# A change to a kernel

A Trainium2 kernel in Tile. Each change is traced through the code before it is run; then its result is given, and at the end why.

## The inputs

From the reference program:

~~~python
kernel_name = 'mk_macaron_d1_jaxref_r8_2f255a'
_drawn_inputs = setup_inputs
def setup_inputs(seed: int=0):
    np.random.seed(seed)
    _w = jnp.asarray
    def _L0_attn_setup():
        import jax, jax.numpy as jnp
        import numpy as np
        D_INNER = 256
        D_STATE = 16
        key = jax.random.key(seed)
        k1, k2 = jax.random.split(key)
        B, L = (4, 256)
        x = jax.random.normal(k1, (B, L, D_INNER), dtype=jnp.float32)
        A_init = jnp.arange(1, D_STATE + 1, dtype=jnp.float32)
        A_log = jnp.log(jnp.broadcast_to(A_init[None, :], (D_INNER, D_STATE)))
        D = jnp.ones((D_INNER,), dtype=jnp.float32)
        fan_in = D_INNER
        bound = 1.0 / np.sqrt(fan_in)
        W_xproj = jax.random.uniform(k2, (D_INNER + 2 * D_STATE, D_INNER), minval=-bound, maxval=bound, dtype=jnp.float32)
        return {'x': x, 'A_log': A_log, 'D': D, 'W_xproj': W_xproj}
    _L0_attn_in = _L0_attn_setup()
    def _L0_ffn_setup():
        import jax, jax.numpy as jnp
        import numpy as np
        E, TOPK, H, I, NSH = (8, 2, 256, 640, 2)
        B, S = (2, 128)
        key = jax.random.key(seed)
        ks = jax.random.split(key, 8)
        sc = 0.02
        return {'x': jax.random.normal(ks[0], (B, S, H), dtype=jnp.float32), 'w_router': jax.random.normal(ks[1], (E, H), dtype=jnp.float32), 'wg': jax.random.normal(ks[2], (E, I, H), dtype=jnp.float32) * sc, 'wu': jax.random.normal(ks[3], (E, I, H), dtype=jnp.float32) * sc, 'wd': jax.random.normal(ks[4], (E, H, I), dtype=jnp.float32) * sc, 'sg': jax.random.normal(ks[5], (NSH, I, H), dtype=jnp.float32) * sc, 'su': jax.random.normal(ks[6], (NSH, I, H), dtype=jnp.float32) * sc, 'sd': jax.random.normal(ks[7], (NSH, H, I), dtype=jnp.float32) * sc}
    _L0_ffn_in = _L0_ffn_setup()
    _d = {'L0_attn_x': _L0_attn_in['x'], 'L0_attn_A_log': _L0_attn_in['A_log'], 'L0_attn_D': _L0_attn_in['D'], 'L0_attn_W_xproj': _L0_attn_in['W_xproj'], 'L0_ffn_w_router': _L0_ffn_in['w_router'], 'L0_ffn_wg': _L0_ffn_in['wg'], 'L0_ffn_wu': _L0_ffn_in['wu'], 'L0_ffn_wd': _L0_ffn_in['wd'], 'L0_ffn_sg': _L0_ffn_in['sg'], 'L0_ffn_su': _L0_ffn_in['su'], 'L0_ffn_sd': _L0_ffn_in['sd']}
    _x0 = _d['L0_attn_x']
    _d['L0_attn_x'] = jax.random.normal(jax.random.fold_in(jax.random.key(seed), 1), (4, 256, 256), dtype=_x0.dtype)
    del _x0
    return _d
def setup_inputs(seed=0):
    import zlib
    import numpy as np
    out = dict(_drawn_inputs(seed))
    spreads = {'L0_attn_D': (1.0, 0.2)}
    factors = {'L0_ffn_w_router': 4.585, 'L0_ffn_wg': 3.966, 'L0_ffn_wu': 3.882, 'L0_ffn_wd': 3.939}
    for name, (base, spread) in spreads.items():
        noise = np.random.default_rng([zlib.crc32(name.encode()), seed]).standard_normal(out[name].shape)
        drawn = base * np.exp(spread * noise) if base else spread * noise
        out[name] = jnp.asarray(drawn.astype(out[name].dtype))
    for name, factor in factors.items():
        out[name] = (out[name] * factor).astype(out[name].dtype)
    return out
~~~

## The kernel

This version passes the check below.

~~~python
from contextlib import ExitStack
import concourse.bass as bass
import concourse.tile as tile
from concourse import mybir
from concourse.masks import make_identity
from concourse._compat import with_exitstack
F32 = mybir.dt.float32
F16 = mybir.dt.float16
I32 = mybir.dt.int32
AF = mybir.ActivationFunctionType
ALU = mybir.AluOpType
AX = mybir.AxisListType
PSUM = bass.MemoryType.PSUM
DRAM = bass.MemoryType.DRAM
P = 128
T = 1024
H = 256
E = 8
NSH = 2
I = 640
NI = I // P
G2 = 2 * I
NB = 4
NT = T // P
NS = 16
NBLK = (2 * T) // P + E - 1
ROW = 2 * H
SX = 2.0 ** 11
SW = 2.0 ** 8
SH = 2.0 ** 4
SGU = 1.0 / (SX * SW)
SHU = SH * SGU
SY = 0.5 / (SH * SW)
LMIN = -87.25
PLO = ()
LNACT = ()
BIG = 1.5 * P * 2.0 ** 23
S1N = 3
AHEAD = 4
FRONT = 2
LAG = 2
RGU = 6
DS = 3, (3, 4)
DW = 1, (2, 2)
SB = (2, 3, 1, 1)
HB = 3
BB = 3
NAB = 2
NUSUAL = 20
ALIAS = {"kv": "r_gt", "hotb": "r_eq", "bs": "r_pr", "mp": "r_gt", "nbk": "r_gt"}
CHUNKS = ((0, 256), (512, 256), (1024, 128))
PASSES = ((0, 0), (0, 1), (1, 0))
def _drain(g):
    for _ in g:
        pass
def _interleave(*gens):
    live = [[g, n, 0] for g, n in gens]
    while live:
        best = min(live, key=lambda s: s[2] / s[1])
        try:
            next(best[0])
            best[2] += 1
        except StopIteration:
            live.remove(best)
@with_exitstack
def kernel_body(ctx: ExitStack, tc: tile.TileContext, x, wgu, wd, wr, wx, alog, dvec, out):
    nc = tc.nc
    pool = lambda name, bufs, **kw: ctx.enter_context(tc.tile_pool(name=name, bufs=bufs, **kw))
    cp = pool("const", 1)
    wp = pool("weights", 1)
    xtp = pool("xT", 2)
    sm = pool("small", 2)
    dp = pool("dram", 1, space=DRAM)
    w_s = wp.tile([P, NSH, 3, 2, G2], F16, name="w_s")
    w_r = wp.tile([P, E, 3, 2, G2], F16, name="w_r")
    xa = cp.tile([P, NT, H], F32, name="xa")
    x_t = x.rearrange("b (t p) h -> p (b t) h", p=P)
    out_r = out.rearrange("b l h -> (b l) h")
    def region(i):
        return w_s[:, i] if i < NSH else w_r[:, i - NSH]
    def load_expert(i, last):
        e = E + i if i < NSH else i - NSH
        raws = []
        for n, src in enumerate((wgu[e, :, 0], wgu[e, :, 1], wd[e].rearrange("p c h -> p (c h)"))):
            if i == NSH + E - 1:
                for h in (0, I):
                    raw = last.tile([P, I], F32, tag="raw", name=f"raw{n}{h}", bufs=2)
                    nc.sync.dma_start(raw, src[:, h:h + I])
                    raws.append((n, h, I, raw))
            else:
                raw = region(i + 1)[:, n].rearrange("p a c -> p (a c)").bitcast(F32)
                nc.sync.dma_start(raw, src)
                raws.append((n, 0, G2, raw))
        return raws
    def split_expert(i, raws):
        dst = region(i)
        for n, c, w, raw in raws:
            hi, lo = dst[:, n, 0, c:c + w], dst[:, n, 1, c:c + w]
            if (i, n) in PLO:
                nc.scalar.activation(raw, raw, AF.Copy, scale=SW)
                nc.scalar.activation(hi, raw, AF.Copy)
                nc.gpsimd.tensor_tensor(lo, raw, hi, ALU.subtract)
                yield
                continue
            if n == 2 or n == 1 and i >= NSH and i % 2:
                nc.gpsimd.tensor_scalar(hi, raw, SW, 1.0, ALU.mult, ALU.mult)
            else:
                nc.scalar.activation(hi, raw, AF.Copy, scale=SW)
            nc.vector.scalar_tensor_tensor(lo, raw, SW, hi, ALU.mult, ALU.subtract)
            yield
    wr_sb = cp.tile([P, 2, E], F32, name="wr_sb")
    nc.sync.dma_start(xa[:, 0:2], x_t[:, 0:2])
    id32 = cp.tile([P, P], F32, name="id32")
    make_identity(nc, id32)
    id16 = cp.tile([P, P], F16, name="id16")
    nc.vector.tensor_copy(id16, id32)
    mhalf = cp.tile([P, 2], F32, name="mhalf")
    nc.vector.memset(mhalf, -0.5)
    ones16 = cp.tile([P, P], F16, name="ones16")
    nc.vector.memset(ones16, 1.0)
    tri16 = cp.tile([P, P], F16, name="tri16")
    nc.gpsimd.memset(tri16, -1.0)
    nc.gpsimd.affine_select(out=tri16, in_=tri16, compare_op=ALU.is_ge, fill=0.0, base=0,
                            pattern=[[-1, P]], channel_multiplier=1)
    low = cp.tile([P, E, E], F16, name="low")
    nc.gpsimd.memset(low, 0.0)
    nc.gpsimd.affine_select(out=low, in_=low, compare_op=ALU.is_ge, fill=1.0, base=0,
                            pattern=[[-1, E], [1, E]], channel_multiplier=0)
    def iota(shape, pattern, base, mult, name):
        t = cp.tile(shape, F32, name=name)
        nc.gpsimd.iota(t, pattern, base=base, channel_multiplier=mult, allow_small_or_imprecise_dtypes=True)
        return t
    k128 = iota([P, E], [[P, E]], 0, 0, "k128")
    jblk = iota([P, NBLK], [[P, NBLK]], 0, 0, "jblk")
    tok1 = iota([P, 2, NT], [[0, 2], [P, NT]], 1, 1, "tok1")
    dump = iota([P, 1], [[0, 1]], T, 1, "dump")
    row = cp.tile([P, P], F16, name="row")
    nc.gpsimd.iota(row, [[-1, P]], base=0, channel_multiplier=0, allow_small_or_imprecise_dtypes=True)
    chain = cp.tile([P, E * NT], F16, name="chain")
    nc.vector.memset(chain, 1.0)
    nc.vector.memset(chain.rearrange("p (e t) -> p e t", t=NT)[:, :, 0:1], 0.0)
    ones8 = cp.tile([P, E], F32, name="ones8")
    nc.vector.memset(ones8, 1.0)
    vals = cp.tile([P, 2, NT, E], F32, name="vals")
    xs = [dp.tile([T, ROW], F16, name=f"xs{f}") for f in range(2)]
    acc = [dp.tile([T + P, H], F32, name=f"acc{f}") for f in range(2)]
    bc_d = [dp.tile([2 * NS, 256], F32, name=f"bc_d{b}") for b in range(NB)]
    def layernorm(b, tg, scale=1.0):
        xn = sm.tile([P, 2, H], F32, tag="xn", name=f"xn_{tg}{b}", bufs=1)
        st = sm.tile([P, 2, 6], F32, tag="lnst", name=f"lnst_{tg}{b}")
        mv = sm.tile([P, 2, 2], F32, tag="lnmv", name=f"lnmv_{tg}{b}")
        rs = sm.tile([P, 2], F32, tag="lnrs", name=f"lnrs_{tg}{b}")
        for i in range(2):
            nc.vector.bn_stats(st[:, i], xa[:, 2 * b + i])
            nc.vector.bn_aggr(mv[:, i], st[:, i])
        nc.vector.tensor_scalar(rs, mv[:, :, 1], 1e-5, scale ** -2, ALU.add, ALU.mult)
        nc.gpsimd.tensor_tensor(rs, rs, mhalf, ALU.pow)
        if tg in LNACT:
            nb = sm.tile([P, 2], F32, tag="lnnb", name=f"lnnb_{tg}{b}")
            nc.vector.scalar_tensor_tensor(nb, mv[:, :, 0], -1.0, rs, ALU.mult, ALU.mult)
            for i in range(2):
                nc.scalar.activation(xn[:, i], xa[:, 2 * b + i], AF.Identity, bias=nb[:, i:i + 1],
                                     scale=rs[:, i:i + 1])
            return xn
        for i in range(2):
            nc.vector.tensor_scalar(xn[:, i], xa[:, 2 * b + i], mv[:, i, 0:1], rs[:, i:i + 1],
                                    ALU.subtract, ALU.mult)
        return xn
    def transpose32(bank, xn, tg, b):
        pt = bank(f"pt32_{tg}{b}")
        for k in range(2):
            for i in range(2):
                nc.tensor.transpose(pt[:, k * 256 + i * P:k * 256 + (i + 1) * P],
                                    xn[:, i, k * P:(k + 1) * P], id32)
        xnT = sm.tile([P, 2, 256], F32, tag="xnT", name=f"xnT_{tg}{b}")
        nc.scalar.activation(xnT.rearrange("p k l -> p (k l)"), pt, AF.Copy)
        return xnT
    def split_tokens(rows, xn):
        for i in range(2):
            nc.scalar.activation(rows[:, i, 0:H], xn[:, i], AF.Copy)
            nc.gpsimd.tensor_tensor(rows[:, i, H:2 * H], xn[:, i], rows[:, i, 0:H], ALU.subtract)
    def shared_xT(bank, rows, tg, b):
        pt = bank(f"pt16_{tg}{b}", F16, 1024)
        for hl in range(2):
            for k in range(2):
                for i in range(2):
                    o = (hl * 2 + k) * 256 + i * P
                    c = hl * H + k * P
                    nc.tensor.transpose(pt[:, o:o + P], rows[:, i, c:c + P], id16)
        xT = xtp.tile([P, 2, 2, 256], F16, tag="xT", name=f"xT_{tg}{b}")
        nc.scalar.activation(xT.rearrange("p a k l -> p (a k l)"), pt, AF.Copy)
        return xT
    def logits(lg, o, xnT):
        for i in range(2):
            for k in range(2):
                nc.tensor.matmul(lg[:, o + i * E:o + (i + 1) * E], xnT[:, k, i * P:(i + 1) * P], wr_sb[:, k],
                                 start=k == 0, stop=k == 1)
    def routing(rp, f):
        new = lambda shape, s, dt: rp.tile(shape, dt, tag=f"q_{s}", name=f"{s}{f}", bufs=1)
        q = {"cum": new([P, NT, E] if f else [P, E * NT], "cum", F16), "sel": new([P, 2, NT, E], "sel", F16),
             "kk": new([P, 2, NT], "kk", F32), "val": new([P, 2, NT, 3], "val", F16),
             "nrf": new([P, 2, NT], "nrf", F16)}
        if f:
            nc.vector.memset(q["cum"][:, NT - 1], 0.0)
            q["last"] = q["cum"][:, NT - 1]
        else:
            q["last"] = q["cum"].rearrange("p (e t) -> p e t", t=NT)[:, :, NT - 1]
        nc.vector.tensor_copy(q["val"][:, :, :, 0], tok1)
        return q
    def route(rp, bank, lg, q, f, t0, nt):
        nm = lambda s: f"{s}_{f}_{t0}"
        tmp = lambda shape, s, dt=F32: rp.tile(shape, dt, tag=f"r_{s}", name=nm(s), bufs=1)
        N = nt * E
        t1 = t0 + nt
        flat = lambda a: a.rearrange("p t e -> p (t e)")
        ex = tmp([P, N], "ex")
        nc.vector.tensor_scalar(ex, lg[:, :N], LMIN * SX, None, ALU.max)
        nc.scalar.activation(ex, ex, AF.Exp, scale=-1.0 / SX)
        nc.vector.tensor_scalar(ex, ex, 1.0, None, ALU.add)
        sc = vals[:, 1, t0:t1]
        nc.vector.reciprocal(flat(sc), ex)
        full = [P, nt, E, E]
        gt = tmp(full, "gt", F16)
        eq = tmp(full, "eq", F16)
        sj = sc[:, :, None, :].to_broadcast(full)
        se = sc[:, :, :, None].to_broadcast(full)
        nc.vector.tensor_tensor(gt, sj, se, ALU.is_gt)
        nc.vector.tensor_tensor(eq, sj, se, ALU.is_equal)
        nc.vector.tensor_tensor(eq, eq, low[:, None].to_broadcast(full), ALU.mult)
        nc.vector.tensor_tensor(gt, gt, eq, ALU.add)
        rank = tmp([P, nt, E], "rank")
        nc.vector.tensor_reduce(rank, gt, AX.X, ALU.add)
        cum = q["cum"]
        pos = bank(nm("pos"))
        if nt == NT:
            sel16 = tmp([P, N], "sel16", F16)
            nc.vector.tensor_scalar(sel16.rearrange("p (e t) -> p t e", t=NT), rank, 1.5, None, ALU.is_lt)
            nc.vector.tensor_tensor_scan(cum, chain, sel16, 0.0, ALU.mult, ALU.add)
            inc = cum
            out = vals[:, 0].rearrange("p t e -> p e t")
            res = pos[:, :N].rearrange("p (e t) -> p e t", t=NT)
        else:
            sel16 = tmp([P, N], "sel16", F16)
            nc.vector.tensor_scalar(sel16, flat(rank), 1.5, None, ALU.is_lt)
            for i in range(t0, t1):
                nc.vector.tensor_tensor(cum[:, i], cum[:, (i or NT) - 1], sel16[:, (i - t0) * E:(i - t0 + 1) * E],
                                        ALU.add)
            inc = flat(cum[:, t0:t1])
            out = flat(vals[:, 0, t0:t1])
            res = pos[:, :N]
        nc.tensor.matmul(pos[:, :N], tri16, sel16, start=True, stop=False)
        nc.tensor.matmul(pos[:, :N], ones16, inc, start=False, stop=True)
        sel = q["sel"][:, :, t0:t1]
        for a in range(2):
            nc.vector.tensor_scalar(sel[:, a], rank, float(a), None, ALU.is_equal)
        nc.vector.tensor_copy(out, res)
        pr = tmp([P, 2, 2, N], "pr")
        full = [P, 2, 2, N]
        nc.vector.tensor_tensor(
            pr, sel.rearrange("p a t e -> p a (t e)")[:, None].to_broadcast(full),
            vals[:, :, t0:t1].rearrange("p q t e -> p q (t e)")[:, :, None].to_broadcast(full), ALU.mult)
        red = tmp([P, 2, 2, nt], "red")
        nc.vector.tensor_reduce(red.rearrange("p q a t -> p (q a t)"),
                                pr.rearrange("p q a (t e) -> p (q a t) e", e=E), AX.X, ALU.add)
        kr = tmp([P, 2, nt], "kr")
        nrf = q["nrf"][:, :, t0:t1]
        nc.vector.tensor_scalar(kr, red[:, 0], 0.25 - P / 2, BIG, ALU.add, ALU.add)
        nc.vector.scalar_tensor_tensor(nrf, kr, BIG, red[:, 0], ALU.subtract, ALU.subtract)
        nc.vector.tensor_tensor(q["kk"][:, :, t0:t1], red[:, 0], nrf, ALU.add)
        den = tmp([P, nt], "den")
        nc.vector.tensor_tensor(den, red[:, 1, 0], red[:, 1, 1], ALU.add)
        nc.vector.reciprocal(den, den)
        wt = tmp([P, 2, nt], "wt")
        nc.vector.scalar_tensor_tensor(wt, red[:, 1], SX, den[:, None].to_broadcast([P, 2, nt]),
                                       ALU.mult, ALU.mult)
        nc.vector.tensor_copy(q["val"][:, :, t0:t1, 1], wt)
        nc.vector.tensor_tensor(q["val"][:, :, t0:t1, 2], wt, q["val"][:, :, t0:t1, 1], ALU.subtract)
    def finalize(rp, bank, q, f):
        nm = lambda s: f"{s}_{f}"
        new = lambda shape, s, dt=F32: sm.tile(shape, dt, tag=f"z_{s}", name=nm(s), bufs=1)
        tmp = lambda shape, s, dt=F32: rp.tile(shape, dt, tag=ALIAS.get(s, f"z_{s}"), name=nm(s), bufs=1)
        cnt = bank(nm("cnt"))
        nc.tensor.matmul(cnt[:, :E], ones16, q["last"], start=True, stop=True)
        hots = []
        for a in range(2):
            hot = rp.tile([P, NT, P], F16, tag="hh", name=nm(f"hot{a}"), bufs=HB)
            full = [P, NT, P]
            nc.vector.tensor_tensor(hot, row[:, None].to_broadcast(full),
                                    q["nrf"][:, a].unsqueeze(2).to_broadcast(full), ALU.is_equal)
            hots.append(hot)
        nbk = tmp([P, E, E], "nbk")
        nc.vector.tensor_tensor(nbk, cnt[:, :E].unsqueeze(2).to_broadcast([P, E, E]),
                                k128[:, None, :].to_broadcast([P, E, E]), ALU.is_gt)
        nb = tmp([P, E], "nb")
        nc.vector.tensor_reduce(nb, nbk, AX.X, ALU.add)
        end = tmp([P, E], "end")
        nc.vector.tensor_tensor_scan(end, ones8, nb, 0.0, ALU.mult, ALU.add)
        nc.vector.tensor_tensor(nb, end, nb, ALU.subtract)
        bs = tmp([P, 2 * NT, E], "bs")
        nc.vector.tensor_tensor(bs, q["sel"].rearrange("p a t e -> p (a t) e"),
                                nb[:, None].to_broadcast([P, 2 * NT, E]), ALU.mult)
        bk = tmp([P, 2 * NT], "bk")
        nc.vector.tensor_reduce(bk, bs, AX.X, ALU.add)
        nc.vector.scalar_tensor_tensor(bk, bk, float(P), q["kk"].rearrange("p a t -> p (a t)"), ALU.mult, ALU.add)
        hot = tmp([P, 2 * NT, NBLK], "hotb", F16)
        full = [P, 2 * NT, NBLK]
        nc.vector.tensor_tensor(hot, bk.unsqueeze(2).to_broadcast(full), jblk[:, None].to_broadcast(full),
                                ALU.is_equal)
        full = [P, 2 * NT, 3, NBLK]
        kv = tmp(full, "kv", F16)
        nc.vector.tensor_tensor(kv, hot[:, :, None].to_broadcast(full),
                                q["val"].rearrange("p a t c -> p (a t) c").unsqueeze(3).to_broadcast(full),
                                ALU.mult)
        pm = bank(nm("pm"))
        for i in range(2 * NT):
            nc.tensor.matmul(pm[:, :3 * NBLK], hots[i // NT][:, i % NT],
                             kv[:, i].rearrange("p c j -> p (c j)"), start=i == 0, stop=i == 2 * NT - 1)
        le = tmp([1, NBLK, E], "le")
        nc.vector.scalar_tensor_tensor(le, end[0:1, None, :].to_broadcast([1, NBLK, E]), float(P),
                                       jblk[0:1, :, None].to_broadcast([1, NBLK, E]), ALU.mult, ALU.is_le)
        bef = tmp([1, NBLK], "bef")
        nc.vector.tensor_reduce(bef, le, AX.X, ALU.add)
        be = new([1, NBLK], "be", I32)
        nc.vector.tensor_scalar(be, bef, float(E - 1), None, ALU.min)
        mp = tmp([P, 3, NBLK], "mp")
        nc.vector.tensor_copy(mp.rearrange("p c j -> p (c j)"), pm[:, :3 * NBLK])
        src = new([P, NBLK], "src", I32)
        nc.vector.tensor_scalar(src, mp[:, 0], -1.0, 0.0, ALU.add, ALU.max)
        wt = new([P, NBLK], "wt")
        nc.vector.tensor_tensor(wt, mp[:, 1], mp[:, 2], ALU.add)
        nc.vector.tensor_scalar(wt, wt, SY / SX, None, ALU.mult)
        pad = tmp([P, NBLK], "pad")
        nc.vector.tensor_scalar(pad, mp[:, 0], 0.5, dump, ALU.is_lt, ALU.mult)
        dst = new([P, NBLK], "dst", I32)
        nc.vector.tensor_tensor(dst, pad, src, ALU.add)
        used = new([1, 1], "used", I32)
        nc.vector.tensor_copy(used, end[0:1, E - 1:E])
        return be, src, dst, wt, used
    def block_load(rp, bank, plan, f, j):
        xb = rp.tile([P, ROW], F16, tag="xb", name=f"xb_{f}{j}", bufs=4)
        nc.gpsimd.indirect_dma_start(xb, None, xs[f][:, :], bass.IndirectOffsetOnAxis(plan[1][:, j:j + 1], 0))
        return xb
    def block_front(rp, plan, f, j, xb):
        xbT = rp.tile([P, 4, P], F16, tag="xbT", name=f"xbT_{f}{j}", bufs=3)
        nc.sync.dma_start_transpose(xbT, xb)
        return xbT
    def block_up(rp, bank, f, j, ev, xbT, hs, c):
        c0, w = CHUNKS[c]
        gu = bank("gu", f"gu_{f}{j}{c}")
        n = 0
        for k in range(2):
            for xi, wi in PASSES:
                nc.tensor.matmul(gu[:, :2 * w], xbT[:, xi * 2 + k],
                                 w_r[:, bass.ds(ev, 1), k, wi, c0:c0 + 2 * w],
                                 start=n == 0, stop=n == 5)
                n += 1
        sg = rp.tile([P, 256], F32, tag="sg", name=f"sg_{f}{j}{c}")
        nc.scalar.activation(sg[:, :w], gu[:, :w], AF.Silu, scale=SGU)
        nc.vector.scalar_tensor_tensor(sg[:, :w], gu[:, w:2 * w], SHU, sg[:, :w], ALU.mult, ALU.mult)
        hi, lo = (hs[:, q * I + c0 // 2:q * I + c0 // 2 + w] for q in range(2))
        nc.scalar.activation(hi, sg[:, :w], AF.Copy)
        nc.vector.tensor_tensor(lo, sg[:, :w], hi, ALU.subtract)
    def block_turn(rp, f, j, hs):
        hT = rp.tile([P, 2 * NI, P], F16, tag="hT", name=f"hT_{f}{j}", bufs=3)
        nc.sync.dma_start_transpose(hT, hs)
        return hT
    def block_down(rp, bank, plan, f, j, ev, hT):
        py = bank("y", f"py_{f}{j}")
        for c in range(NI):
            nc.tensor.matmul(py, hT[:, c], w_r[:, bass.ds(ev, 1), 2, :, c * H:(c + 1) * H],
                             start=c == 0, stop=False)
            nc.tensor.matmul(py[:, :H], hT[:, NI + c], w_r[:, bass.ds(ev, 1), 2, 0, c * H:(c + 1) * H],
                             start=False, stop=c == NI - 1)
        yo = rp.tile([P, H], F32, tag="yo", name=f"yo_{f}{j}")
        nc.scalar.activation(yo, py[:, :H], AF.Copy, scale=plan[3][:, j:j + 1])
        nc.vector.scalar_tensor_tensor(yo, py[:, H:], plan[3][:, j:j + 1], yo, ALU.mult, ALU.add)
        nc.gpsimd.indirect_dma_start(acc[f][:, :], bass.IndirectOffsetOnAxis(plan[2][:, j:j + 1], 0), yo, None,
                                     compute_op=ALU.add)
    def preload(plan, f):
        x2 = sm.tile([P, FRONT, ROW], F16, tag="xn", name=f"xb_{f}", bufs=1)
        t2 = sm.tile([P, FRONT, 4, P], F16, tag="xnT", name=f"xbT_{f}")
        for j in range(FRONT):
            nc.gpsimd.indirect_dma_start(x2[:, j], None, xs[f][:, :],
                                         bass.IndirectOffsetOnAxis(plan[1][:, j:j + 1], 0))
            nc.sync.dma_start_transpose(t2[:, j], x2[:, j])
        return {j: t2[:, j] for j in range(FRONT)}
    def run_blocks(plan, f, j0, j1, pre):
        with tc.tile_pool(name=f"rps{f}_{j0}", bufs=1, space=PSUM) as rps, \
                tc.tile_pool(name=f"routed{f}_{j0}", bufs=2) as rp:
            nbuf = {"gu": RGU, "y": 8 - RGU}
            bank = lambda tag, name, dt=F32, w=512: rps.tile([P, w], dt, tag=tag, name=name, bufs=nbuf[tag])
            xb = {j: block_load(rp, bank, plan, f, j) for j in range(j0 + len(pre), min(j0 + AHEAD, j1))}
            xbT = dict(pre) or {j: block_front(rp, plan, f, j, xb.pop(j)) for j in range(j0, min(j0 + FRONT, j1))}
            ev, hT = {}, {}
            for j in range(j0, j1 + LAG):
                if j < j1:
                    ev[j] = nc.tensor.value_load(plan[0][0:1, j:j + 1], min_val=0, max_val=E - 1)
                    hs = rp.tile([P, 2 * I], F16, tag="hs", name=f"hs_{f}{j}")
                    for c in range(3):
                        block_up(rp, bank, f, j, ev[j], xbT[j], hs, c)
                    hT[j] = block_turn(rp, f, j, hs)
                if j + FRONT < j1:
                    xbT[j + FRONT] = block_front(rp, plan, f, j + FRONT, xb.pop(j + FRONT))
                if j + AHEAD < j1:
                    xb[j + AHEAD] = block_load(rp, bank, plan, f, j + AHEAD)
                if j - LAG >= j0:
                    block_down(rp, bank, plan, f, j - LAG, ev.pop(j - LAG), hT.pop(j - LAG))
    def routed(plan, f, pre):
        run_blocks(plan, f, 0, NUSUAL, pre)
        used = nc.values_load(plan[4][0:1, 0:1], min_val=2 * T // P, max_val=NBLK)
        with tc.If(used > NUSUAL):
            run_blocks(plan, f, NUSUAL, NBLK, {})
    def shared_ffn(sh, gub, yb, xT, f, b, tanh, depth, bufs):
        def up(s, c):
            gu = gub(f"sgu_{f}{b}{s}{c}")
            blk = min(c // 2, 2)
            w = CHUNKS[blk][1]
            go = CHUNKS[blk][0] + (c - 2 * blk) * P
            for q, o in enumerate((go, go + w)):
                n = 0
                for k in range(2):
                    for xi, wi in PASSES:
                        nc.tensor.matmul(gu[:, q * 256:(q + 1) * 256], w_s[:, s, k, wi, o:o + P],
                                         xT[:, xi, k], start=n == 0, stop=n == 5)
                        n += 1
            th = sh.tile([P, 256], F32, tag="sth", name=f"sth_{f}{b}{s}{c}", bufs=bufs[0])
            if tanh:
                nc.scalar.activation(th, gu[:, :256], AF.Tanh, scale=0.5 * SGU)
                nc.vector.scalar_tensor_tensor(th, th, 1.0, gu[:, :256], ALU.add, ALU.mult)
                nc.vector.scalar_tensor_tensor(th, th, 0.5 * SGU * SHU, gu[:, 256:], ALU.mult, ALU.mult)
            else:
                nc.scalar.activation(th, gu[:, :256], AF.Silu, scale=SGU)
                nc.vector.scalar_tensor_tensor(th, gu[:, 256:], SHU, th, ALU.mult, ALU.mult)
            hT = sh.tile([P, 2, 256], F16, tag="shT", name=f"shT_{f}{b}{s}{c}", bufs=bufs[1])
            nc.scalar.activation(hT[:, 0], th, AF.Copy)
            nc.gpsimd.tensor_tensor(hT[:, 1], th, hT[:, 0], ALU.subtract)
            return hT
        py = yb(f"spy_{f}{b}")
        def down(s, c, hT):
            for i in range(2):
                for n, (hi, wi) in enumerate(PASSES):
                    nc.tensor.matmul(py[:, i * H:(i + 1) * H], hT[:, hi, i * P:(i + 1) * P],
                                     w_s[:, s, 2, wi, c * H:(c + 1) * H],
                                     start=s == 0 and c == 0 and i == 0 and n == 0,
                                     stop=s == NSH - 1 and c == NI - 1 and n == 2, skip_group_check=True)
        pend = []
        for s in range(NSH):
            for c in range(NI):
                pend.append((s, c, up(s, c)))
                if len(pend) > depth:
                    down(*pend.pop(0))
                yield
        for args in pend:
            down(*args)
        xv = xa[:, 2 * b:2 * b + 2].rearrange("p t h -> p (t h)")
        nc.vector.scalar_tensor_tensor(xv, py, SY, xv, ALU.mult, ALU.add)
        yield
    def ssm_pre(ap, bank, gub, dtxb, b):
        xn = layernorm(b, "s")
        xnT = transpose32(bank, xn, "s", b)
        yield
        pb = bank(f"pb_{b}")
        for k in range(2):
            nc.tensor.matmul(pb[:2 * NS, :256], wx_sb[:, k, H:], xnT[:, k], start=k == 0, stop=k == 1)
        bc = ap.tile([2 * NS, 256], F32, tag="r_pr", name=f"bc_{b}", bufs=1)
        nc.vector.tensor_copy(bc, pb[:2 * NS, :256])
        nc.sync.dma_start(bc_d[b], bc)
        yield
        pd = bank(f"pd_{b}")
        for m in range(2):
            for k in range(2):
                nc.tensor.matmul(pd[:, m * 256:(m + 1) * 256], wx_sb[:, k, m * P:(m + 1) * P], xnT[:, k],
                                 start=k == 0, stop=k == 1)
        dt = ap.tile([P, 2, 256], F32, tag="dt", name=f"dt_{b}")
        dtf = dt.rearrange("p m l -> p (m l)")
        nc.scalar.activation(dtf, pd, AF.Abs)
        nc.scalar.activation(dtf, dtf, AF.Exp, scale=-1.0)
        nc.scalar.activation(dtf, dtf, AF.Ln, bias=1.0)
        nc.vector.scalar_tensor_tensor(dtf, pd, 0.0, dtf, ALU.max, ALU.add)
        yield
        dtx = dtxb(f"dtx_{b}")
        nc.vector.tensor_tensor(dtx, dtf, xnT.rearrange("p m l -> p (m l)"), ALU.mult)
        return dt, dtx, xnT
    def ssm_slices(ap, abb, py, b, dt, dtx, xnT):
        def head(n):
            bb = ap.tile([P, 256], F32, tag="bb", name=f"bb_{b}{n}", bufs=BB)
            cb = ap.tile([P, 256], F32, tag="cb", name=f"cb_{b}{n}", bufs=BB)
            nc.sync.dma_start(bb, bc_d[b][n:n + 1].to_broadcast([P, 256]))
            nc.sync.dma_start(cb, bc_d[b][NS + n:NS + n + 1].to_broadcast([P, 256]))
            ab = abb[n % len(abb)]
            for m in range(2):
                nc.scalar.activation(ab[:, m * 256 + 1:(m + 1) * 256], dt[:, m, 1:], AF.Exp,
                                     scale=a_neg[:, m, n:n + 1])
            hh = ap.tile([P, 2, 256], F32, tag="hh", name=f"hh_{b}{n}", bufs=HB)
            nc.vector.tensor_tensor(hh, dtx.rearrange("p (m l) -> p m l", m=2),
                                    bb[:, None].to_broadcast([P, 2, 256]), ALU.mult)
            return hh, cb, ab
        for m in range(2):
            nc.scalar.activation(xnT[:, m], xnT[:, m], AF.Copy, scale=d_sb[:, m:m + 1])
        nc.tensor.matmul(py, id32, xnT.rearrange("p m l -> p (m l)"), start=True, stop=False)
        nxt = head(0)
        for n in range(NS):
            hh, cb, ab = nxt
            if n + 1 < NS:
                nxt = head(n + 1)
            hf = hh.rearrange("p m l -> p (m l)")
            nc.vector.tensor_tensor_scan(hf, ab, hf, 0.0, ALU.mult, ALU.add)
            nc.gpsimd.tensor_tensor(hh, hh, cb[:, None].to_broadcast([P, 2, 256]), ALU.mult)
            nc.tensor.matmul(py, id32, hf, start=False, stop=n == NS - 1)
            yield
    def ssm_post(ap, bank, py, b):
        yT = ap.tile([P, 2, 256], F32, tag="io", name=f"yT_{b}", bufs=1)
        nc.scalar.activation(yT.rearrange("p m l -> p (m l)"), py, AF.Copy)
        pt = bank(f"pty_{b}")
        for i in range(2):
            for m in range(2):
                nc.tensor.transpose(pt[:, i * 256 + m * P:i * 256 + (m + 1) * P],
                                    yT[:, m, i * P:(i + 1) * P], id32)
        xv = xa[:, 2 * b:2 * b + 2].rearrange("p t h -> p (t h)")
        nc.vector.tensor_tensor(xv, pt, xv, ALU.add)
    xT1 = {}
    with tc.tile_pool(name="aps", bufs=1, space=PSUM) as aps, tc.tile_pool(name="stage", bufs=1) as stp:
        mk = lambda tag, bufs: (lambda name, dt=F32, w=512: aps.tile([P, w], dt, tag=tag, name=name, bufs=bufs))
        bank, gub, yb, rbank = mk("t", SB[0]), mk("gu", SB[1]), mk("y", SB[2]), mk("r", SB[3])
        lg = mk("lg", 1)("lg_0")
        rows = stp.tile([P, NT, ROW], F16, name="rows0")
        q0 = routing(stp, 0)
        raws = {}
        plans = []
        pres = []
        zero = stp.tile([P, P], F32, name="zero")
        nc.gpsimd.memset(zero, 0.0)
        xn = layernorm(0, "f0", SX)
        split_tokens(rows[:, 0:2], xn)
        nc.scalar.dma_start(xs[0][0:2 * P].rearrange("(t p) c -> p t c", p=P), rows[:, 0:2])
        xT1[0] = shared_xT(bank, rows[:, 0:2], "f0", 0)
        raws[0] = load_expert(0, stp)
        nc.sync.dma_start(wr_sb, wr)
        for t in range(2, NT, 2):
            nc.sync.dma_start(xa[:, t:t + 2], x_t[:, t:t + 2])
        for i in range(1, NSH + E):
            raws[i] = load_expert(i, stp)
        wx_sb = cp.tile([P, 2, H + 2 * NS], F32, name="wx_sb")
        nc.sync.dma_start(wx_sb, wx)
        a_neg = cp.tile([P, 2, NS], F32, name="a_neg")
        nc.sync.dma_start(a_neg, alog)
        d_sb = cp.tile([P, 2], F32, name="d_sb")
        nc.sync.dma_start(d_sb, dvec)
        nc.sync.dma_start(acc[0].rearrange("(p j) (g h) -> p (j g) h", p=P, g=2),
                          zero[:, None, :].to_broadcast([P, 2 * NT + 2, P]))
        nc.sync.dma_start(acc[1][T:T + P].rearrange("p (g h) -> p g h", g=2),
                          zero[:, None, :].to_broadcast([P, 2, P]))
        _drain(split_expert(0, raws[0]))
        def dispatch0():
            logits(lg, 0, transpose32(bank, xn, "f0", 0))
            yield
            for b in range(1, NB):
                xb = layernorm(b, "f0", SX)
                split_tokens(rows[:, 2 * b:2 * b + 2], xb)
                nc.sync.dma_start(xs[0][2 * b * P:(2 * b + 2) * P].rearrange("(t p) c -> p t c", p=P),
                                  rows[:, 2 * b:2 * b + 2])
                logits(lg, 2 * b * E, transpose32(bank, xb, "f0", b))
                yield
            route(stp, rbank, lg, q0, 0, 0, NT)
            yield
            plans.append(finalize(stp, rbank, q0, 0))
            pres.append(preload(plans[0], 0))
            yield
        def s1():
            for b in range(S1N):
                if b:
                    xT1[b] = shared_xT(bank, rows[:, 2 * b:2 * b + 2], "f0", b)
                yield from shared_ffn(stp, gub, yb, xT1[b], 0, b, False, *DS)
            for b in range(S1N, NB):
                xT1[b] = shared_xT(bank, rows[:, 2 * b:2 * b + 2], "f0", b)
            yield
        def splits():
            for i in range(1, NSH + E):
                yield from split_expert(i, raws[i])
        _interleave((s1(), S1N * 11), (dispatch0(), 8), (splits(), 30))
    routed(plans[0], 0, pres[0])
    with tc.tile_pool(name="cps", bufs=1, space=PSUM) as cps, tc.tile_pool(name="ssm", bufs=2) as ap:
        mk = lambda tag, bufs: (lambda name, dt=F32, w=512: cps.tile([P, w], dt, tag=tag, name=name, bufs=bufs))
        bank, gub, yb, pyb, dtxb = mk("t", 1), mk("gu", 2), mk("y", 1), mk("py", 1), mk("dtx", 1)
        pbank, rbank = mk("p", 1), mk("r", 1)
        abb = [ap.tile([P, 512], F32, name=f"ab{i}", bufs=1) for i in range(NAB)]
        for ab in abb:
            nc.vector.memset(ab.rearrange("p (m l) -> p m l", m=2)[:, :, 0:1], 0.0)
        q1 = routing(ap, 1)
        state = {}
        nc.scalar.activation(a_neg, a_neg, AF.Exp)
        nc.vector.tensor_scalar(a_neg, a_neg, -1.0, None, ALU.mult)
        def combine(b):
            ra = ap.tile([P, 2, H], F32, tag="io", name=f"ra_{b}", bufs=1)
            nc.sync.dma_start(ra, acc[0][2 * b * P:(2 * b + 2) * P].rearrange("(t p) h -> p t h", p=P))
            xv = xa[:, 2 * b:2 * b + 2]
            nc.vector.tensor_tensor(xv, ra, xv, ALU.add)
        def pre(b):
            combine(b)
            yield
            state[b] = yield from ssm_pre(ap, pbank, gub, dtxb, b)
        def slices(b):
            py = pyb(f"ppy_{b}")
            yield from ssm_slices(ap, abb, py, b, *state[b])
            ssm_post(ap, bank, py, b)
            yield
        def prep(b):
            xn = layernorm(b, "f1", SX)
            xnT = transpose32(bank, xn, "f1", b)
            rows = ap.tile([P, 2, ROW], F16, tag="rows", name=f"rows1_{b}", bufs=1)
            lg = rbank(f"lg_1{b}")
            logits(lg, 0, xnT)
            split_tokens(rows, xn)
            yield
            xT1[b] = shared_xT(bank, rows, "f1", b)
            yield
            nc.sync.dma_start(xs[1][2 * b * P:(2 * b + 2) * P].rearrange("(t p) c -> p t c", p=P), rows)
            route(ap, bank, lg, q1, 1, 2 * b, 2)
            if b == NB - 1:
                plans.append(finalize(ap, bank, q1, 1))
                pres.append(preload(plans[1], 1))
            yield
        def s2(b):
            if b < 0:
                yield from shared_ffn(ap, gub, yb, xT1[3], 0, 3, True, *DW)
            else:
                yield from prep(b)
                yield from shared_ffn(ap, gub, yb, xT1[b], 1, b, True, *DW)
                nc.sync.dma_start(acc[1][2 * b * P:(2 * b + 2) * P].rearrange("(t p) h -> p t h", p=P),
                                    xa[:, 2 * b:2 * b + 2])
                yield
        _drain(pre(0))
        for b in range(NB):
            def chain(b=b):
                yield from slices(b)
            gens = [(chain(), 17), (s2(b - 1), 17)]
            if b + 1 < NB:
                gens.insert(0, (pre(b + 1), 40))
            _interleave(*gens)
        _drain(s2(NB - 1))
    routed(plans[1], 1, pres[1])
    nc.sync.dma_start(out_r.rearrange("(p r) h -> p (r h)", p=P), acc[1][0:T].rearrange("(p r) h -> p (r h)", p=P))
def _layout(inputs):
    import numpy as np
    g = {k[3:]: np.asarray(v) for k, v in inputs.items()}
    wg = np.concatenate([g["ffn_wg"], g["ffn_sg"]]).transpose(0, 2, 1)
    wu = np.concatenate([g["ffn_wu"], g["ffn_su"]]).transpose(0, 2, 1)
    parts = []
    for c0, w in CHUNKS:
        parts += [wg[:, :, c0 // 2:c0 // 2 + w], wu[:, :, c0 // 2:c0 // 2 + w]]
    wgu = np.concatenate(parts, axis=2).reshape(E + NSH, 2, P, G2).transpose(0, 2, 1, 3)
    wd = np.concatenate([g["ffn_wd"], g["ffn_sd"]]).transpose(0, 2, 1)
    wd = wd.reshape(E + NSH, NI, P, H).transpose(0, 2, 1, 3)
    halves = lambda a: a.reshape((2, P) + a.shape[1:]).swapaxes(0, 1)
    arrays = {
        "x": g["attn_x"],
        "wgu": wgu,
        "wd": wd,
        "wr": halves(g["ffn_w_router"].T),
        "wx": halves(g["attn_W_xproj"].T),
        "alog": halves(g["attn_A_log"]),
        "dvec": halves(g["attn_D"]),
    }
    return {k: np.ascontiguousarray(v) for k, v in arrays.items()}
def build(arrays):
    import concourse.bacc as bacc
    nc = bacc.Bacc("TRN2", target_bir_lowering=False, num_devices=1)
    args = [nc.dram_tensor(k, a.shape, mybir.dt.from_np(a.dtype), kind="ExternalInput").ap()
            for k, a in arrays.items()]
    args.append(nc.dram_tensor("out", (NB, 256, H), F32, kind="ExternalOutput").ap())
    with tile.TileContext(nc, schedule_with_timeline_sim=True) as tc:
        kernel_body(tc, *args)
    return nc
def kernel(**inputs):
    from concourse.bass_utils import run_bass_kernel_spmd
    arrays = _layout(inputs)
    nc = build(arrays)
    r = run_bass_kernel_spmd(nc, [arrays], core_ids=[0])
    return r.results[0]["out"]
~~~

## The check

Each version is built for the chip and then run in the instruction-level simulator with its race detector on. The run must end, and the outputs must be finite and agree with the reference within bounds. A version can fail by a data race, a semaphore race, a deadlock, NaN or inf, wrong values, a read of memory that it has not written, or a refusal by the build. The simulator fills memory that was never written with NaN and refuses most reads of bytes that still belong to an earlier tile. Tile gives a tile its slot at its first write; tiles of one tag take their slots in the order in which the code first writes them, while other ready work may be reordered; a deadlock over slots is found when the kernel is built. The race detector takes semaphore waits and drains, with what follows from them, as order. Queue order serves between TensorE's matmuls and transposes, except in the row-tile case below; on another engine it does not order a compute instruction's write after an earlier compute instruction's read, whatever the distance. It also counts as data races, when nothing orders them, two engines on one PSUM bank and 32-partition quadrant, reads included; two matmuls from different row tiles of one tiling mode into one bank and quadrant; and two Pool instructions in which different Q7 cores both read or both write the same 16 partitions, the cores being counted from each operand's start partition. A wait on an engine's compute instruction covers its earlier compute instructions. Most reads of SBUF or PSUM bytes last written under another tensor's name are refused, padding included.

## Change 1, to the kernel above

~~~diff
--- before.py
+++ after.py
@@ -110,6 +110,11 @@
             yield
     wr_sb = cp.tile([P, 2, E], F32, name="wr_sb")
     nc.sync.dma_start(xa[:, 0:2], x_t[:, 0:2])
+    nc.sync.dma_start(xa[:, 2:4], x_t[:, 2:4])
+    nc.sync.dma_start(wr_sb, wr)
+    nc.sync.dma_start(xa[:, 4:NT], x_t[:, 4:NT])
+    a_neg = cp.tile([P, 2, NS], F32, name="a_neg")
+    nc.sync.dma_start(a_neg, alog)
     id32 = cp.tile([P, P], F32, name="id32")
     make_identity(nc, id32)
     id16 = cp.tile([P, P], F16, name="id16")
@@ -534,23 +539,16 @@
         split_tokens(rows[:, 0:2], xn)
         nc.scalar.dma_start(xs[0][0:2 * P].rearrange("(t p) c -> p t c", p=P), rows[:, 0:2])
         xT1[0] = shared_xT(bank, rows[:, 0:2], "f0", 0)
-        raws[0] = load_expert(0, stp)
-        nc.sync.dma_start(wr_sb, wr)
-        for t in range(2, NT, 2):
-            nc.sync.dma_start(xa[:, t:t + 2], x_t[:, t:t + 2])
-        for i in range(1, NSH + E):
+        for i in range(NSH + E):
             raws[i] = load_expert(i, stp)
         wx_sb = cp.tile([P, 2, H + 2 * NS], F32, name="wx_sb")
         nc.sync.dma_start(wx_sb, wx)
-        a_neg = cp.tile([P, 2, NS], F32, name="a_neg")
-        nc.sync.dma_start(a_neg, alog)
         d_sb = cp.tile([P, 2], F32, name="d_sb")
         nc.sync.dma_start(d_sb, dvec)
         nc.sync.dma_start(acc[0].rearrange("(p j) (g h) -> p (j g) h", p=P, g=2),
                           zero[:, None, :].to_broadcast([P, 2 * NT + 2, P]))
         nc.sync.dma_start(acc[1][T:T + P].rearrange("p (g h) -> p g h", g=2),
                           zero[:, None, :].to_broadcast([P, 2, P]))
-        _drain(split_expert(0, raws[0]))
         def dispatch0():
             logits(lg, 0, transpose32(bank, xn, "f0", 0))
             yield
@@ -562,6 +560,8 @@
                 logits(lg, 2 * b * E, transpose32(bank, xb, "f0", b))
                 yield
             route(stp, rbank, lg, q0, 0, 0, NT)
+            nc.scalar.activation(a_neg, a_neg, AF.Exp)
+            nc.gpsimd.tensor_scalar(a_neg, a_neg, -1.0, 1.0, ALU.mult, ALU.mult)
             yield
             plans.append(finalize(stp, rbank, q0, 0))
             pres.append(preload(plans[0], 0))
@@ -575,9 +575,9 @@
                 xT1[b] = shared_xT(bank, rows[:, 2 * b:2 * b + 2], "f0", b)
             yield
         def splits():
-            for i in range(1, NSH + E):
+            for i in range(NSH + E):
                 yield from split_expert(i, raws[i])
-        _interleave((s1(), S1N * 11), (dispatch0(), 8), (splits(), 30))
+        _interleave((s1(), S1N * 11), (dispatch0(), 1000), (splits(), 33))
     routed(plans[0], 0, pres[0])
     with tc.tile_pool(name="cps", bufs=1, space=PSUM) as cps, tc.tile_pool(name="ssm", bufs=2) as ap:
         mk = lambda tag, bufs: (lambda name, dt=F32, w=512: cps.tile([P, w], dt, tag=tag, name=name, bufs=bufs))
@@ -588,8 +588,6 @@
             nc.vector.memset(ab.rearrange("p (m l) -> p m l", m=2)[:, :, 0:1], 0.0)
         q1 = routing(ap, 1)
         state = {}
-        nc.scalar.activation(a_neg, a_neg, AF.Exp)
-        nc.vector.tensor_scalar(a_neg, a_neg, -1.0, None, ALU.mult)
         def combine(b):
             ra = ap.tile([P, 2, H], F32, tag="io", name=f"ra_{b}", bufs=1)
             nc.sync.dma_start(ra, acc[0][2 * b * P:(2 * b + 2) * P].rearrange("(t p) h -> p t h", p=P))
~~~

### Trace

1. The hunks in order.
- Prologue: loads of `xa[:, 2:4]`, `wr_sb`, `xa[:, 4:NT]` and `a_neg` move to just after the first `xa` load; `a_neg` is allocated there from `cp`.
- Stage setup: the old `wr_sb`, `xa` and `a_neg` loads go, and one loop now calls `load_expert` for all ten experts. `_drain(split_expert(0, raws[0]))` is removed.
- `dispatch0`: `Exp` on ScalarE and a negation on GpSimd of `a_neg` follow `route`.
- `splits`: the range now starts at 0, so it writes region 0, which is `w_s[:, 0]`.
- `_interleave`: the weight of `dispatch0` goes from 8 to 1000, that of `splits` from 30 to 33.
- Second scope: the old `Exp` and negation of `a_neg` are removed.

2. Input loads. `x_t` is [128, 8, 256]. The slices 0:2, 2:4 and 4:8 cover all eight token tiles once each, as 0:2, 2:4, 4:6 and 6:8 did. `wr_sb` is allocated on the line above the new DMAs and is first read by `logits`. `layernorm(0, ...)` reads `xa[:, 0:2]`, and batches 1 to 3 read the rest later, in `dispatch0`. Every read follows its load in code order, and Tile makes the waits from the access history. This hunk closes.

3. `a_neg`. The load writes [128, 2, 16] under the name `a_neg`. In `dispatch0`, `nc.scalar.activation(a_neg, a_neg, AF.Exp)` is followed by `nc.gpsimd.tensor_scalar(a_neg, a_neg, -1.0, 1.0, ALU.mult, ALU.mult)`. Both operands are in SBUF, so the rule of the Trainium skill's PSUM page that GpSimd cannot reach PSUM is not touched. The two-multiply form is also used by `split_expert`. The value is -exp(alog)·1.0, as before. The only reader is `scale=a_neg[:, m, n:n + 1]` in `ssm_slices`, after `routed(plans[0], ...)`. Is the transform done twice? The old pair in the second scope is deleted, so it is done once. This closes.

4. Raw staging. For `i` from 0 to 8, `load_expert(i)` writes its raw words into `region(i + 1)`; expert 9 uses six `raw` tiles from `stp`, two slots. Could `split_expert(i)` overwrite raw data still needed? Raw of expert i lies in region i+1, written by split i+1, which comes after split i in `splits`. At i=1 the raw for expert 1 is in region 2, and split 1 writes region 1, whose raw was consumed by split 0. At i=9 the splits release the `raw` slots in the order n=0, 1, 2, each with two halves. No cycle shows, because split 9 needs nothing from `dispatch0`. This closes, and it also shows that no load ever stages into region 0.

5. Who writes `w_s[:, 0]`? The staged raws of experts 0 to 8 go to regions 1 to 9. So the only writer of region 0 is `split_expert(0, raws[0])`, through `hi, lo = dst[:, n, 0, c:c + w], dst[:, n, 1, c:c + w]`. Before the change it was drained ahead of `_interleave`. Now it runs only as the first part of `splits()`.

6. Is the first split traced ahead of the first reader? `_interleave` makes `live` in argument order: `s1`, `dispatch0`, `splits`, each at count 0. `min(live, key=lambda s: s[2] / s[1])` sees 0/33, 0/1000 and 0/33. A tie in `min` returns the first element, so the first `next` goes to `s1`. After it `s1` is at 1/33; `dispatch0` and `splits` are at 0, and `dispatch0` goes next, to 0.001. Only then does `splits`, still at 0, take its first step. After that `dispatch0` runs its remaining steps, since 7/1000 is below 1/33.

7. What does that first step of `s1` emit? At b=0 the line `if b:` skips `shared_xT`, and `xT1[0]` already exists. `shared_ffn` allocates `py` and enters s=0, c=0: `pend.append((s, c, up(s, c)))`, before its `yield`. In `up(0, 0)`, `blk` is 0, `w` is 256 and `go` is 0, so `o` takes 0 and 256. The matmuls take `w_s[:, s, k, wi, o:o + P]`: columns 0:128 and 256:384 of region 0, for k=0 with wi=0 and 1, and for k=1 with wi=0 and 1. No instruction traced so far has written any of those bytes.

8. Could Tile reorder the split ahead of the matmul? The matmul reads and the later split writes the same bytes, so the access history records a write after a read. The split must wait for the matmul; reordering keeps that edge. The inversion therefore holds on every schedule.

9. Could the bytes hold something valid? `w_s` is from `weights`, a one-buffer pool opened at the start, and is written first by `load_expert(0)`, in region 1 only. So the tile has its slot, but region 0 holds what the simulator put there: the NaN fill. Nothing in the kernel memsets `w_s`.

10. Later trips. The second `s1` step, `up(0, 1)`, follows the first `splits` step, which has written n=0 only: k=0 of region 0. It also reads k=1, index n=1, with `go` 128. With `s1` and `splits` both at 1/33 after `dispatch0` has ended, the tie again goes to `s1`, so `up(0, 1)` comes before the split of n=1. A second unwritten read follows. `down` reads n=2 at `depth` 3, on the fourth trip, when `splits` has done its n=2 step, so that one is in order.

11. The rest of the new interleave. Running `dispatch0` early lets `route`, `finalize` and `preload` be traced before most shared work. `rows` is one tile for all eight token tiles in `stp`, so the later `shared_xT` reads still find their data. PSUM stays at 2+3+1+1+1 = 8 banks. Nothing else fails ahead of step 7.

12. Weighing. One fault is certain on every schedule: the first shared-expert matmul uses weights in `w_s[:, 0]` that nothing has written, because `s1` wins the tie against `splits`. If the simulator did not name the read itself, the NaN fill would show up through `gu` and `th`, so E is the near neighbour. The cause is the unwritten read, so the forecast is that the version fails on it.

Verdict before the run: it reads memory that it has not written, or goes out of bounds (chance of passing: 3 in 100).

### Result

The version read memory that it had not written, or went out of bounds.

~~~text
RuntimeError: Attempt to read data for sbuf tensor w_s_69 (id: 6) accessed memory that's uninitialized
~~~

## Trying a fix

Steps 5 to 7 found this fault, and step 10 its second half. The message's `w_s` is the tile whose region 0 `up(0, 0)` reads before `splits` writes it. A repair must trace parts n=0 and n=1 first; two empty turns of `s1` supply both.

~~~diff
--- before.py
+++ after.py
@@ -568,4 +568,6 @@
             yield
         def s1():
+            yield
+            yield
             for b in range(S1N):
                 if b:
~~~

With equal weights of 33, `s1` reaches `up(0, 0)` at count 2, when `splits` has also done two parts: n=0 and n=1. The first `down` comes three turns later, after n=2; expert 1 is needed at count 7, after its parts 4 and 5. `dispatch0` keeps its weight, and no space total changes. What remains is a slot deadlock that the two empty turns might bring; the tags keep their order. Chance of passing: 86 in 100.

The patched version passed the check.

The run confirms that two empty turns cure the fault: both parts are now traced before `up(0, 0)`. The input loads, the early `a_neg` and the weight 1000 stay, though no run tested those hunks alone. Shared work starts two turns later in the trace, behind the first two parts of `splits`. The order rests on the two weights of 33, not on a guard. The patched version was not run on a chip.

## Why change 1 failed

The deciding rule comes from two places: the tie in `min` of `_interleave`, which goes to the first generator listed, and the stated check that refuses a read of unwritten memory. The tie is not the whole of it: had it gone to `splits`, one step would have written n=0 only, and `up(0, 0)` also reads k=1, so two parts must come first. Before the change, `_drain(split_expert(0, raws[0]))` protected these lines, since it traced all three parts of expert 0 ahead of every generator step.

A chip would meet the fault too: its early matmuls would multiply whatever SBUF holds there, and no later instruction recomputes them (not run).

The trace in hindsight. The forecast was right. Step 6 decided it, with step 5 for the sole writer and step 7 for the columns; steps 8 and 9 shut out reordering and stale data. Step 2 is off by a line: the first `xa` load stands between the allocation of `wr_sb` and the new DMAs, which leaves its finding as it was. The patched version has no second read like that of step 10 either: `up(0, 1)` now comes a turn after `up(0, 0)`, when k=1 is already split. Step 11's bank sum, 2+3+1+1+1 = 8, holds, and its finding that the early `dispatch0` breaks nothing agrees with the run of the patched version. Step 12 left the NaN route open; the message settles that the read itself was refused.

To carry over. When an up-front drain of a producer is folded into a round-robin of generators, work out by hand the order of the steps, ties included, and check that each consumer step reads only what earlier steps have written.
